# A change to a kernel

A Trainium2 kernel in Tile for eight cores. Each change is traced through the code before it is run; then its result is given, and at the end why.

## The inputs

From the reference program:

~~~python
kernel_name = 'mk_xattn_ffn_d2_seqx_r8_83f753'
~~~

The reference program's inputs, by name, type and shape, before any split over the cores:

~~~text
x: bfloat16 [8, 128, 512]
ctx_4096: bfloat16 [8, 128, 512]
L0_xattn_Wq: bfloat16 [512, 512]
L0_xattn_bq: bfloat16 [512]
L0_xattn_Wk: bfloat16 [512, 128]
L0_xattn_bk: bfloat16 [128]
L0_xattn_Wv: bfloat16 [512, 128]
L0_xattn_bv: bfloat16 [128]
L0_xattn_Wo: bfloat16 [512, 512]
L0_xattn_bo: bfloat16 [512]
L0_ffn_gate_w: bfloat16 [16, 512]
L0_ffn_bias: bfloat16 [16]
L0_ffn_Wg: bfloat16 [16, 256, 512]
L0_ffn_Wu: bfloat16 [16, 256, 512]
L0_ffn_Wd: bfloat16 [16, 512, 256]
L0_ffn_Sg: bfloat16 [256, 512]
L0_ffn_Su: bfloat16 [256, 512]
L0_ffn_Sd: bfloat16 [512, 256]
L1_xattn_Wq: bfloat16 [512, 4096]
L1_xattn_Wk: bfloat16 [512, 512]
L1_xattn_Wv: bfloat16 [512, 512]
L1_xattn_Wo: bfloat16 [4096, 512]
L1_ffn_weight: bfloat16 [512, 512]
L1_ffn_lora_A: bfloat16 [8, 512, 16]
L1_ffn_lora_B: bfloat16 [8, 16, 512]
L1_ffn_gw1: bfloat16 [32, 512]
L1_ffn_gb1: bfloat16 [32]
L1_ffn_ln_gamma: bfloat16 [32]
L1_ffn_ln_beta: bfloat16 [32]
L1_ffn_gw2: bfloat16 [8, 32]
L1_ffn_gb2: bfloat16 [8]
~~~

## The kernel

This version passes the check below. Parts that the changes do not touch are left out, as marked.

~~~python
import math
from concourse import mybir
from concourse.libnrt import PhysicalAddress, get_dma_mask_from_physical, logical_to_physical_core_id
from concourse.masks import make_identity
from concourse.kernels.custom_comms.mesh import tile_mesh_allgather_device, tile_mesh_alltoall_device
BF = mybir.dt.bfloat16
HF = mybir.dt.float16
F32 = mybir.dt.float32
ACT = mybir.ActivationFunctionType
ALU = mybir.AluOpType
AX = mybir.AxisListType
G8 = [list(range(8))]
ALLAX = ("core_a", "core_b", "hbm")
def input_shard_spec():
    return {
        "x": (ALLAX, None, None),
        "ctx_4096": (ALLAX, None, None),
        "L0_ffn_Wg": (ALLAX, None, None),
        "L0_ffn_Wu": (ALLAX, None, None),
        "L0_ffn_Wd": (ALLAX, None, None),
    }
def kernel(tc, ins, outs):
    nc = tc.nc
    out = outs[0]
    P = 128
    V, S, T, GP = nc.vector, nc.scalar, nc.tensor, nc.gpsimd
    with tc.tile_pool(name="w", bufs=1) as wp, tc.tile_pool(name="sb", bufs=1) as sb, \
            tc.tile_pool(name="wk", bufs=3) as wk, tc.psum_pool(name="ps", bufs=2) as ps:
        def load(name, shape, ap, dt=BF, tag=None, bufs=1):
            t = wp.tile(shape, dt, name=name, tag=tag or name, bufs=bufs)
            nc.sync.dma_start(out=t[:], in_=ap)
            return t
        def kview(ap):
            return ap.rearrange("(k p) n -> p k n", p=P)
        def bcast(name, ap, n):
            return load(name, [P, n], ap.rearrange("(o n) -> o n", o=1).to_broadcast([P, n]))
        x = load("x", [P, 512], ins["x"][0, :, :])
        warm = wp.tile([P, 4], F32, name="warm")
        nc.gpsimd.memset(warm[:], 0.0)
        rows = wp.tile([1, 1280], BF, name="rows")
        wq0 = sb.tile([P, 2, 4, 256], BF, name="wq0", tag="s4a")
        wq0v = kview(ins["L0_xattn_Wq"][:, :])
        nc.sync.dma_start(out=wq0[:, 0], in_=wq0v[:, :, 0:256])
        ctx = load("ctx", [P, 512], ins["ctx_4096"][0, :, :])
        wk0 = load("wk0", [P, 4, 128], kview(ins["L0_xattn_Wk"][:, :]))
        nc.sync.dma_start(out=wq0[:, 1], in_=wq0v[:, :, 256:512])
        wv0 = load("wv0", [P, 4, 128], kview(ins["L0_xattn_Wv"][:, :]))
        wo0 = sb.tile([P, 4, 512], BF, name="wo0", tag="s4b")
        nc.sync.dma_start(out=wo0[:], in_=kview(ins["L0_xattn_Wo"][:, :]))
        wg_r = load("wg_r", [P, 4, 512], ins["L0_ffn_Wg"].rearrange("e (c p) h -> p (e c) h", p=P), tag="raw4", bufs=3)
        wu_r = load("wu_r", [P, 4, 512], ins["L0_ffn_Wu"].rearrange("e (c p) h -> p (e c) h", p=P), tag="raw4", bufs=3)
        sg_r = load("sg_r", [P, 2, 512], kview(ins["L0_ffn_Sg"][:, :]))
        su_r = load("su_r", [P, 2, 512], kview(ins["L0_ffn_Su"][:, :]))
        sd_r = load("sd_r", [P, 4, 256], kview(ins["L0_ffn_Sd"][:, :]))
        gw_r = load("gw_r", [16, 512], ins["L0_ffn_gate_w"][:, :])
        gbias = bcast("gbias", ins["L0_ffn_bias"], 16)
        wd_r = load("wd_r", [P, 8, 256], ins["L0_ffn_Wd"].rearrange("e (c p) i -> p (e c) i", p=P), tag="raw4", bufs=3)
        wk1 = load("wk1", [P, 4, 512], kview(ins["L1_xattn_Wk"][:, :]))
        wv1 = wp.tile([P, 4, 512], BF, name="wv1")
        gw1_r = wp.tile([32, 512], BF, name="gw1_r")
        gw2_r = wp.tile([8, 33], BF, name="gw2_r")
        gb1 = wp.tile([P, 32], BF, name="gb1")
        lnp = wp.tile([32, 2], BF, name="lnp")
        w1_r = wp.tile([P, 4, 512], BF, name="w1_r", tag="raw4", bufs=3)
        la = wp.tile([P, 4, 8, 16], BF, name="la")
        lb = wp.tile([P, 512], BF, name="lb")
        def late_loads():
            nc.sync.dma_start(out=wv1[:], in_=kview(ins["L1_xattn_Wv"][:, :]))
            nc.sync.dma_start(out=gw1_r[:], in_=ins["L1_ffn_gw1"][:, :])
            nc.sync.dma_start(out=gw2_r[:, 0:32], in_=ins["L1_ffn_gw2"][:, :])
            nc.sync.dma_start(out=gw2_r[:, 32:33], in_=ins["L1_ffn_gb2"].rearrange("(p o) -> p o", o=1))
            nc.sync.dma_start(out=gb1[:], in_=ins["L1_ffn_gb1"].rearrange("(o n) -> o n", o=1).to_broadcast([P, 32]))
            nc.sync.dma_start(out=lnp[:, 0:1], in_=ins["L1_ffn_ln_gamma"].rearrange("(p o) -> p o", o=1))
            nc.sync.dma_start(out=lnp[:, 1:2], in_=ins["L1_ffn_ln_beta"].rearrange("(p o) -> p o", o=1))
            nc.sync.dma_start(out=w1_r[:], in_=kview(ins["L1_ffn_weight"][:, :]))
            for k in range(4):
                nc.sync.dma_start(out=la[:, k], in_=ins["L1_ffn_lora_A"][:, k * P:(k + 1) * P, :].rearrange("e p r -> p e r"))
            nc.sync.dma_start(out=lb[:], in_=ins["L1_ffn_lora_B"].rearrange("e r o -> (e r) o"))
        wq1 = wp.tile([P, 4, 4096], BF, name="wq1")
        wq1v = kview(ins["L1_xattn_Wq"][:, :])
        wo1 = wp.tile([P, 32, 512], BF, name="wo1")
        wo1v = kview(ins["L1_xattn_Wo"][:, :])
        ET = mybir.EngineType
        with tc.manual_schedule(engines={ET.PE, ET.Activation, ET.DVE}):
            for o, n_, nm_ in ((768, 512, "bq"), (512, 128, "bk"), (0, 512, "bo"), (640, 128, "bv")):
                nc.scalar.dma_start(out=rows[:, o:o + n_], in_=ins["L0_xattn_" + nm_].rearrange("(o n) -> o n", o=1))
                if nm_ == "bq":
                    S.activation(warm[:, 2:3], warm[:, 0:1], ACT.Exp)
            ones = wp.tile([P, P], HF, name="ones")
            V.memset(ones[:], 1.0)
            ident = wp.tile([P, P], BF, name="ident")
            make_identity(nc, ident[:])
            identh = wp.tile([P, P], HF, name="identh")
            make_identity(nc, identh[:])
            mhalf = wp.tile([P, 1], F32, name="mhalf")
            V.memset(mhalf[:], -0.5)
            onesb = wp.tile([P, P], BF, name="onesb")
            V.memset(onesb[:], 1.0)
            def mmt():
                return ps.tile([P, 512], F32, tag="mm", name="mm", bufs=2)
            def bigt():
                return ps.tile([P, 2, 512], F32, tag="big", name="big", bufs=2)
            def trt(dt=BF, tag="tr"):
                return ps.tile([P, 8, P], dt, tag=tag, name="tr", bufs=2 if tag == "mm" else 1)
            def vcopy(o, i):
                V.tensor_copy(o, i)
            def scopy(o, i):
                S.copy(o, i)
            def transposes(pairs_in, dest, eng, tag="tr"):
                dt = pairs_in[0].dtype
                t = trt(dt, tag)
                n = len(pairs_in)
                rows = pairs_in[0].shape[0]
                for i, a in enumerate(pairs_in):
                    T.transpose(t[:, i, 0:rows], a, (ident if dt == BF else identh)[0:rows, 0:rows])
                eng(dest, t[:, 0:n, 0:rows])
            def rstd(chunks, st=None, n=2, keep=None):
                if st is None:
                    n = len(chunks)
                    st = wk.tile([P, 2, 6], F32, tag="st", name="st")
                    for i, c in enumerate(chunks):
                        V.bn_stats(st[:, i, :], c)
                if keep:
                    mv = sb.tile([P, 2], F32, name=keep + "m")
                    rs = sb.tile([P, 1], F32, name=keep + "r")
                else:
                    mv = wk.tile([P, 2], F32, tag="mv", name="mv")
                    rs = wk.tile([P, 1], F32, tag="rs", name="rs")
                V.bn_aggr(mv[:], st[:, 0:n, :])
                V.tensor_scalar(mv[:, 1:2], mv[:, 1:2], 1e-5, None, ALU.add)
                GP.tensor_tensor(rs[:], mv[:, 1:2], mhalf[:], ALU.pow)
                return mv[:, 0:1], rs[:]
            def halves(t):
                return [t[:, 0:256], t[:, 256:512]]
            def ln_hi(src, chunks, name, st=None):
                m, r = rstd(chunks, st)
                t = sb.tile([P, 512], HF, name=name, tag="lnh")
                V.tensor_scalar(t[:], src, m, r, ALU.subtract, ALU.mult)
                return t, m, r
            def tr512(src, name, eng, ptag="tr", tag=None):
                d = sb.tile([P, 4, P], src.dtype, name=name, tag=tag or name)
                transposes([src[:, k * P:(k + 1) * P] for k in range(4)], d[:], eng, ptag)
                return d
            def warmup(n, o=None):
                o = bigt()[:, 0, :] if o is None else o
                c = o.shape[-1] // P
                for i in range(n):
                    T.matmul(o, ones[:], ones[:].unsqueeze(1).to_broadcast([P, c, P]), start=True, stop=True)
            wb = bigt()
            warmup(5, wb[:, 0, :])
            xT = tr512(x, "xT", scopy, tag="xT")
            m0, r0 = rstd([x[:]], keep="ln0")
            sml = sb.tile([P, 8], F32, name="sml")
            nm0, mr0, inv0, negm, rr = (sml[:, i:i + 1] for i in range(5))
            V.tensor_scalar(nm0, m0, -1.0, None, ALU.mult)
            kpad = sb.tile([P, 8, 32], HF, name="kpad")
            GP.memset(kpad[:], 0.0)
            GP.memset(kpad[:, :, 16:17], 1.0)
            qpad = [sb.tile([P, 4, 4, 32], HF, name=f"qpad{i}") for i in range(2)]
            for q in qpad:
                GP.memset(q[:], 0.0)
            vaug = sb.tile([P, 8, 17], HF, name="vaug")
            GP.memset(vaug[:, :, 16:17], 1.0)
            identf = wp.tile([P, P], F32, name="identf")
            make_identity(nc, identf[:])
            sel2 = wp.tile([2, 2, P], HF, name="sel2")
# ... lines 167 to 170 left out
            wsa = sb.tile([P, 4, 256], F32, name="wsa", tag="c4")
            wsb = sb.tile([P, 4], HF, name="wsb")
            GP.tensor_tensor(wsa[:], wo0[:, :, 0:256], wo0[:, :, 256:512], ALU.add)
            n_ = 128
            while n_ >= 1:
                GP.tensor_tensor(wsa[:, :, 0:n_] if n_ > 1 else wsb[:].unsqueeze(2), wsa[:, :, 0:n_], wsa[:, :, n_:2 * n_], ALU.add)
                n_ //= 2
            cs = [bigt(), bigt()]
            tq = [mmt(), mmt()]
            qT1 = []
            kT = sb.tile([P, 2, P], HF, name="kT")
            ctxT = None
            def gjd(ap):
                return ap.rearrange("p (j g d) -> p g j d", j=4, g=4)
            def qproj(hh):
                for k in range(4):
                    T.matmul(cs[hh][:, 0, 0:256], onesb[:], gjd(wq0[:, hh, k, :]), start=(k == 0), stop=(k == 3))
                for k in range(4):
                    T.matmul(tq[hh][:, 0:256], xT[:, k, :], gjd(wq0[:, hh, k, :]), start=(k == 0), stop=(k == 3))
            def qfix(hh):
                u = wk.tile([P, 256], F32, tag="sgl", name="qu", bufs=2)
                V.scalar_tensor_tensor(u[:], cs[hh][:, 0, 0:256], mr0, bqs[:, hh, :], ALU.mult, ALU.add)
                V.scalar_tensor_tensor(qpad[hh][:].rearrange("p g j d -> p (g j) d")[:, :, 0:16], tq[hh][:, 0:256].rearrange("p (a d) -> p a d", d=16), r0,
                                       u[:].rearrange("p (a d) -> p a d", d=16), ALU.mult, ALU.add)
            def qtrans(hh, eng, tag="tr"):
                qT = sb.tile([P, 4, P], HF, name=f"qT0{hh}")
                transposes([qpad[hh][:, g].rearrange("p a b -> p (a b)") for g in range(4)], qT[:], eng, tag)
                qT1.append(qT)
            warmup(1, wb[:, 0, :])
            bqs = sb.tile([P, 2, 256], F32, name="bqs", tag="fa")
            t = ps.tile([P, 512], F32, tag="aux", name="bqp", bufs=1)
            for hh in range(2):
                T.matmul(t[:, hh * 256:(hh + 1) * 256], onesb[0:1, :], gjd(rows[:, 768 + hh * 256:1024 + hh * 256]), start=True, stop=True)
            S.copy(bqs[:].rearrange("p h n -> p (h n)"), t[:])
            for k in range(4):
                T.matmul(cs[0][:, 0, 0:256], onesb[:], gjd(wq0[:, 0, k, :]), start=(k == 0), stop=(k == 3))
            V.scalar_tensor_tensor(mr0, m0, -1.0, r0, ALU.mult, ALU.mult)
            for k in range(4):
                T.matmul(tq[0][:, 0:256], xT[:, k, :], gjd(wq0[:, 0, k, :]), start=(k == 0), stop=(k == 3))
            ctxT = tr512(ctx, "ctxT", scopy)
            qfix(0)
            tk = ps.tile([P, 512], F32, tag="aux", name="tk", bufs=1)
            for o, w_ in ((0, wk0), (128, wv0)):
                T.matmul(tk[:, o:o + 128], onesb[0:1, :], rows[:, 512 + o:640 + o], start=True, stop=False)
                for k in range(4):
                    T.matmul(tk[:, o:o + 128], ctxT[:, k, :], w_[:, k, :], start=False, stop=(k == 3))
            S.copy(kpad[:, :, 0:16], tk[:, 0:128].rearrange("p (h d) -> p h d", h=8))
            S.copy(vaug[:, :, 0:16], tk[:, 128:256].rearrange("p (h d) -> p h d", h=8))
            qtrans(0, vcopy)
            transposes([kpad[:, h2 * 4:(h2 + 1) * 4, :].rearrange("p a b -> p (a b)") for h2 in range(2)], kT[:], scopy, "aux")
            qproj(1)
            qfix(1)
            V.reciprocal(inv0, r0)
            bos = sb.tile([1, 2], F32, name="bos")
            bosb = sb.tile([1, 1], HF, name="bosb")
            junk = sb.tile([1, 512], BF, name="junk", tag="y0")
            S.activation(junk[:], rows[:, 0:512], ACT.Copy, accum_out=bos[:, 0:1])
            S.copy(bosb[:], bos[:, 0:1])
            wgT = sb.tile([P, 4, 4, P], BF, name="wgT")
            wuT = sb.tile([P, 4, 4, P], BF, name="wuT")
            sgT = sb.tile([P, 2, 4, P], BF, name="sgT")
            suT = sb.tile([P, 2, 4, P], BF, name="suT")
            sdT = sb.tile([P, 2, 4, P], BF, name="sdT")
            wdT = sb.tile([P, 2, 2, 4, P], BF, name="wdT")
            gwT = sb.tile([P, 4, 16], F32, name="gwT")
            def wgu(r, d, ec, eng, tag="mm"):
                transposes([r[:, ec + a, k * P:(k + 1) * P] for a in range(2) for k in range(4)],
                           d[:, ec:ec + 2].rearrange("p a k i -> p (a k) i"), eng, tag)
            def wsd(r, d, eng, tag="mm"):
                transposes([r[:, hc, c * P:(c + 1) * P] for c in range(2) for hc in range(4)],
                           d.rearrange("p c h n -> p (c h) n"), eng, tag)
            mxs = [sb.tile([P, 4, 4], F32, name=f"mx{hh}") for hh in range(2)]
            qT2 = [sb.tile([P, 4, P], HF, name=f"qT2{hh}") for hh in range(2)]
            pT0 = sb.tile([P, 8, 512], HF, name="pT0", tag="A8")
            y0 = sb.tile([P, 512], HF, name="y0")
            y0T = sb.tile([P, 4, P], HF, name="y0T", tag="lnh")
            def S0(hh, hj):
                b = mmt()
                pr = slice(32 * hj, 32 * hj + 32)
                for g in range(4):
                    T.matmul(b[:, g * P:(g + 1) * P], qT1[hh][pr, g, :], kT[pr, hh, :], start=True, stop=True)
                V.tensor_reduce(mxs[hh][:, hj, :], b[:].rearrange("p (g k) -> p g k", g=4), AX.X, ALU.max)
            def NM0(hh, jp):
                js = slice(2 * jp, 2 * jp + 2)
                V.tensor_scalar(qpad[hh][:, :, js, 16], mxs[hh][:, js, :].rearrange("p j g -> p g j"), -1.0, None, ALU.mult)
            def TQ0(hh, jp):
                t = trt(HF)
                for g in range(4):
                    T.transpose(t[:, g, :], qpad[hh][:, g].rearrange("p a b -> p (a b)"), identh[:])
                pr = slice(64 * jp, 64 * jp + 64)
                S.copy(qT2[hh][pr], t[pr, 0:4, :])
            def ST0(hh, jp):
                b = bigt()
                for j2 in range(2):
                    hj = jp * 2 + j2
                    pr = slice(32 * hj, 32 * hj + 32)
                    T.matmul(b[:, j2, :], kT[pr, hh, :], qT2[hh][pr].rearrange("p a b -> p (a b)"), start=True, stop=True)
                h0 = hh * 4 + jp * 2
                S.activation(pT0[:, h0:h0 + 2, :], b[:], ACT.Exp, scale=0.25)
            def AV0(i):
                t = ps.tile([P, 512], F32, tag="tr", name="av0", bufs=1)
                for j2 in range(2):
                    for g in range(4):
                        n = j2 * 4 + g
                        T.matmul(t[:, n * 17:(n + 1) * 17], pT0[:, 2 * i + j2, g * P:(g + 1) * P], vaug[:, 2 * i + j2, :],
                                 start=True, stop=True)
                tv = t[:, 0:136].rearrange("p (i d) -> p i d", d=17)
                rc = wk.tile([P, 8], F32, tag="rc", name="rc")
                V.reciprocal(rc[:], tv[:, :, 16])
                V.tensor_tensor(y0[:, i * P:(i + 1) * P].rearrange("p (i d) -> p i d", d=16), tv[:, :, 0:16],
                                rc[:].unsqueeze(2).to_broadcast([P, 8, 16]), ALU.mult)
            def WO0(i):
                T.transpose(yt[:, 0, i, :], y0[:, i * P:(i + 1) * P], identh[:])
                V.tensor_copy(y0T[:, i, :], yt[:, 0, i, :])
                T.matmul(tm[:, 0:1], y0T[:, i, :], wsb[:, i:i + 1], start=False, stop=(i == 3))
                T.matmul(to[:], y0T[:, i, :], wo0[:, i, :], start=False, stop=(i == 3))
            def wgu2t(r):
                t = ps.tile([P, 2, 8, P], BF, tag="big", name="wt", bufs=2)
                for a in range(4):
                    for k in range(4):
                        T.transpose(t[:, a // 2, (a % 2) * 4 + k, :], r[:, a, k * P:(k + 1) * P], ident[:])
                return t
            def wgu2e(t, d, h2, eng):
                eng(d[:, 2 * h2:2 * h2 + 2].rearrange("p a k i -> p (a k) i"), t[:, h2])
            wm = ps.tile([P, 512], F32, tag="aux", name="wm", bufs=1)
            S0(0, 0)
            S0(0, 1)
            qtrans(1, scopy)
            NM0(0, 0)
            warmup(1, wm[:])
            S0(0, 2)
            S0(0, 3)
            TQ0(0, 0)
            NM0(0, 1)
            S0(1, 0)
            warmup(1, wm[:])
            ST0(0, 0)
            S0(1, 1)
            TQ0(0, 1)
            NM0(1, 0)
            S0(1, 2)
            warmup(1, wm[:])
            ST0(0, 1)
            S0(1, 3)
            TQ0(1, 0)
            NM0(1, 1)
            warmup(2, wm[:])
            ST0(1, 0)
            warmup(1, wm[:])
            TQ0(1, 1)
            warmup(1, wm[:])
            AV0(0)
            wm, to = mmt(), mmt()
            tm = ps.tile([P, 512], F32, tag="aux", name="tm", bufs=1)
            T.matmul(tm[:, 0:1], onesb[0:1, :], bosb[:], start=True, stop=False)
            T.matmul(to[:], onesb[0:1, :], rows[:, 0:512], start=True, stop=False)
            T.matmul(to[:], ident[:], x[:], start=False, stop=False)
            ST0(1, 1)
            AV0(1)
            warmup(2, wm[:])
            AV0(2)
            yt = ps.tile([P, 2, 8, P], HF, tag="big", name="yt", bufs=2)
            WO0(0)
            WO0(1)
            AV0(3)
            WO0(2)
            warmup(2, wm[:])
            WO0(3)
            warmup(2, wm[:])
            V.tensor_scalar(negm, tm[:, 0:1], -1.0 / 512, nm0, ALU.mult, ALU.add)
            xc = sb.tile([P, 512], HF, name="xc", tag="lnh")
            xhT = [sb.tile([P, 2, P], HF, name=f"xhT{i}") for i in range(2)]
            xall = [sb.tile([P, 8, 256], HF, name=f"xall{i}") for i in range(2)]
            rbo = sb.tile([P, P], HF, name="rbo")
            rball = sb.tile([P, 8, P], HF, name="rball")
            for half in range(2):
                hs = slice(half * 256, half * 256 + 256)
                V.tensor_scalar(xc[:, hs], to[:, hs], negm, r0, ALU.add, ALU.mult)
                transposes([xc[:, half * 256 + k * P:half * 256 + (k + 1) * P] for k in range(2)], xhT[half][:], scopy,
                           "aux" if half else "tr")
            transposes([gw_r[:, k * P:(k + 1) * P] for k in range(4)], gwT[:], scopy)
            tg = wgu2t(wg_r)
            with tc.collective(replica_groups=G8, shared_outs=[xall[0][:], xall[1][:], rball[:]], sems=3) as cc:
                for half in range(2):
                    cc.remote_dma_broadcast_einops(xall[half][:], xhT[half][:].rearrange("p k t -> p (k t)"), remote_sem=cc.sems[half],
                                                   repeat="R p f -> S p R f")
                m1, r1 = rstd([to[:]], keep="ln1")
                tu = wgu2t(wu_r)
                wgu2e(tu, wuT, 0, vcopy)
                wgu2e(tg, wgT, 0, scopy)
                V.tensor_tensor(rr, r1, inv0, ALU.mult)
                dg = sb.tile([P, P], HF, name="dg")
                V.tensor_scalar(dg[:], identh[:], rr, None, ALU.mult)
                t = mmt()
                T.matmul(t[:, 0:P], ones[:], dg[:], start=True, stop=True)
                S.copy(rbo[:], t[:, 0:P])
                cc.remote_dma_broadcast_einops(rball[:], rbo[:], remote_sem=cc.sems[2], repeat="R p f -> S p R f")
                for half in range(2):
# ... lines 369 to 372 left out
            xf = sb.tile([P, 512], F32, name="xf", tag="fa")
            V.tensor_scalar(xf[:], to[:], m1, r1, ALU.subtract, ALU.mult)
            wgu2e(tg, wgT, 1, scopy)
            t = ps.tile([P, 512], F32, tag="aux", name="xft", bufs=1)
            for k in range(4):
                T.transpose(t[:, k * P:(k + 1) * P], xf[:, k * P:(k + 1) * P], identf[:])
            wgu2e(tu, wuT, 1, vcopy)
            xfT = sb.tile([P, 4, P], F32, name="xfT", tag="fb")
            S.copy(xfT[:], t[:].rearrange("p (k n) -> p k n", k=4))
            x1 = sb.tile([P, 512], F32, name="x1", tag="f2", bufs=2)
            V.tensor_copy(x1[:], to[:])
            gb05 = sb.tile([P, 16], F32, name="gb05")
            V.tensor_scalar(gb05[:], gbias[:], 0.5, None, ALU.add)
            t = mmt()
            warmup(2, t[:])
            for k in range(4):
                T.matmul(t[:, 0:16], xfT[:, k, :], gwT[:, k, :], start=(k == 0), stop=(k == 3))
            th = wk.tile([P, 16], F32, tag="th", name="th")
            S.activation(th[:], t[:, 0:16], ACT.Tanh, scale=0.5)
            S.activation(warm[:, 0:1], th[:, 0:1], ACT.Silu)
            sc = sb.tile([P, 16], F32, name="sc")
            V.scalar_tensor_tensor(sc[:], th[:], 0.5, gb05[:], ALU.mult, ALU.add)
            m8 = wk.tile([P, 8], F32, tag="m8", name="m8")
            V.max(m8[:], sc[:])
            msk = sb.tile([P, 16], F32, name="msk")
            V.scalar_tensor_tensor(msk[:], sc[:], m8[:, 3:4], sc[:], ALU.is_ge, ALU.mult)
            den = wk.tile([P, 2], F32, tag="den", name="den")
            V.tensor_reduce(den[:, 0:1], m8[:, 0:4], AX.X, ALU.add)
            V.tensor_scalar(den[:, 0:1], den[:, 0:1], 1e-20, None, ALU.add)
            V.reciprocal(den[:, 1:2], den[:, 0:1])
            cw = sb.tile([P, 16], HF, name="cw")
            V.tensor_scalar(cw[:], msk[:], den[:, 1:2], None, ALU.mult)
            cwall = sb.tile([2, 8, P], HF, name="cwall")
            def send_cw():
                tt = trt(HF)
                T.transpose(tt[0:16, 0, :], cw[:], identh[:])
                cwT = sb.tile([16, P], HF, name="cwT")
                V.tensor_copy(cwT[:], tt[0:16, 0, :])
                tile_mesh_alltoall_device(tc, cwall[:], cwT[:], "R (S e) t -> S e R t", sizes={"S": 8}, replica_groups=G8)
                GP.tensor_copy(wq1[0:2, 0, 0:4096:1024], cwall[0:2, 0, 0:4])
                for j in range(4):
                    nc.sync.dma_start(out=wq1[:, :, j * 1024:(j + 1) * 1024], in_=wq1v[:, :, j * 1024:(j + 1) * 1024])
            kT1 = sb.tile([P, 4, 256], HF, name="kT1")
            v1 = sb.tile([P, 2, 512], HF, name="v1")
            def k1(srcT, c, eng):
                t = mmt()
                for j in range(4):
                    for k in range(4):
                        T.matmul(t[:, j * P:(j + 1) * P], wk1[:, k, j * P:(j + 1) * P], srcT[:, k, :],
                                 start=(k == 0), stop=(k == 3))
                eng(kT1[:, :, c * P:(c + 1) * P], t[:].rearrange("p (j n) -> p j n", j=4))
            def v1_(srcT, c, eng):
                t = mmt()
                for k in range(4):
                    T.matmul(t[:], srcT[:, k, :], wv1[:, k, :], start=(k == 0), stop=(k == 3))
                eng(v1[:, c, :], t[:])
            zs = sb.tile([P, 2, P], HF, name="zs")
            gs = sb.tile([P, 2, P], HF, name="gs")
            def shared_up():
                wgu(sg_r, sgT, 0, scopy, "aux")
                wgu(su_r, suT, 0, scopy, "tr")
                g_ = bigt()
                for i, w_ in enumerate((sgT, suT)):
                    for c in range(2):
                        for k in range(4):
                            T.matmul(g_[:, i, c * P:(c + 1) * P], w_[:, c, k, :], xhT[k // 2][:, k % 2, :], start=(k == 0), stop=(k == 3))
                V.tensor_tensor(gs[:], g_[:, 0, 0:256].rearrange("p (c n) -> p c n", c=2), rbo[:].unsqueeze(1).to_broadcast([P, 2, P]), ALU.mult)
                sgl = wk.tile([P, 512], HF, tag="sgl", name="sgl", bufs=2)
# ... lines 441 to 443 left out
            x1s = sb.tile([P, 512], F32, name="x1s", tag="f2", bufs=2)
            def shared_down():
                wsd(sd_r, sdT[:], scopy, "tr")
                t = mmt()
                for c in range(2):
                    T.matmul(t[:], zs[:, c, :], sdT[:, c].rearrange("p a b -> p (a b)"), start=(c == 0), stop=(c == 1))
                V.tensor_tensor(x1s[:], t[:], x1[:], ALU.add)
            cwb = sb.tile([P, 2, 1024], HF, name="cwb", tag="c4")
            zT = sb.tile([P, 4, 1024], HF, name="zT", tag="A8")
            obuf = [sb.tile([P, 8, 256], HF, name=f"obuf{i}", tag=("s4a", "s4b")[i]) for i in range(2)]
            xv = [a[:].rearrange("p r (k t) -> p r k t", k=2) for a in xall]
            zus = {}
            bg = {}
            def GUM(hf, ec, ks, between=None):
                if (hf, ec) not in bg:
                    bg[hf, ec] = bigt()
                b = bg[hf, ec]
                for w_, i in ((wgT, 0), (wuT, 1)):
                    for k in ks:
                        T.matmul(b[:, i, :], w_[:, ec, k, :], xv[k // 2][:, hf * 4:(hf + 1) * 4, k % 2, :],
                                 start=(k == 0), stop=(k == 3))
                    if between and i == 0:
                        between()
            def GUE(hf, ec):
                b = bg[hf, ec]
                gr = wk.tile([P, 1024], HF, tag="pr", name="gr", bufs=3)[:, 0:512]
                V.tensor_tensor(gr, b[:, 0, :], rball[:, hf * 4:(hf + 1) * 4, :].rearrange("p a b -> p (a b)"), ALU.mult)
                sgl = wk.tile([P, 512], HF, tag="sgl", name="sgl", bufs=2)
                S.activation(sgl[:], gr, ACT.Silu)
                zu = wk.tile([P, 512], HF, tag="zq", name="zu", bufs=4)
                V.tensor_tensor(zu[:], sgl[:], b[:, 1, :], ALU.mult)
                zus[hf, ec] = zu
            def GU(hf, ec, between=None):
                GUM(hf, ec, range(4), between)
                GUE(hf, ec)
            def Z(hf, ec):
                V.tensor_tensor(zT[:, ec, hf * 512:(hf + 1) * 512], zus[hf, ec][:], cwb[:, ec // 2, hf * 512:(hf + 1) * 512], ALU.mult)
            order = [(hf, ec) for hf in range(2) for ec in range(4)]
            def cwbc(h2):
                for e in range(2):
                    t = mmt()
                    T.matmul(t[:], sel2[:, e, :], cwall[:, h2 * 4:(h2 + 1) * 4, :].rearrange("p a b -> p (a b)"),
                             start=True, stop=True)
                    V.tensor_tensor(cwb[:, e, h2 * 512:(h2 + 1) * 512], t[:],
                                    rball[:, h2 * 4:(h2 + 1) * 4, :].rearrange("p a b -> p (a b)"), ALU.mult)
# ... lines 489 to 498 left out
            GU(0, 3)
            wsd(wd_r[:, 0:4], wdT[:, 0], scopy, "aux")
            cwbc(1)
            Z(0, 1)
            for i in range(4, 8):
# ... lines 504 to 507 left out
                if i == 5:
                    wsd(wd_r[:, 4:8], wdT[:, 1], scopy, "aux")
            Z(1, 2)
            Z(1, 3)
            oall = [sb.tile([P, 8, 256], HF, name=f"oall{i}") for i in range(2)]
            def down(half):
                for rp in range(4):
                    t = mmt()
                    for r in (2 * rp, 2 * rp + 1):
                        for ec in range(4):
                            T.matmul(t[:, (r % 2) * 256:(r % 2 + 1) * 256], zT[:, ec, r * P:(r + 1) * P],
                                     wdT[:, ec // 2, ec % 2, 2 * half:2 * half + 2].rearrange("p a b -> p (a b)"),
                                     start=(ec == 0), stop=(ec == 3))
                    (vcopy if rp % 2 else scopy)(obuf[half][:, 2 * rp:2 * rp + 2, :], t[:].rearrange("p (r n) -> p r n", r=2))
            down(0)
            down(1)
            with tc.collective(replica_groups=G8, shared_outs=[oall[0][:], oall[1][:]], sems=2) as cc:
# ... lines 525 to 527 left out
                for half in range(2):
                    cc.wait_inc(cc.sems[half], 16, acquire=[oall[half][:]])
            S.activation(warm[:, 1:2], obuf[1][:, 7, 0:1], ACT.Exp, scale=0.0)
            k1(ctxT, 0, scopy)
            x2 = sb.tile([P, 512], F32, name="x2", tag="f2", bufs=2)
            st2 = wk.tile([P, 2, 6], F32, tag="st", name="st")
            def x2sum(half):
                t = mmt()
                hs = slice(half * 256, half * 256 + 256)
                for r in range(8):
                    T.matmul(t[:, 0:256], identh[:], oall[half][:, r, :], start=(r == 0), stop=(r == 7))
                V.tensor_tensor(x2[:, hs], t[:, 0:256], x1s[:, hs], ALU.add)
                V.bn_stats(st2[:, half, :], x2[:, hs])
            x2sum(0)
            v1_(ctxT, 0, scopy)
            x2sum(1)
            tt = trt(BF)
# ... lines 545 to 547 left out
            gw1T = sb.tile([P, 4, 32], F32, name="gw1T")
            gw1b = sb.tile([P, 4, 32], BF, name="gw1b")
            gw2T = sb.tile([33, 8], F32, name="gw2T")
            ncs = sb.tile([P, 32], F32, name="ncs")
            lnpf = sb.tile([32, 2], F32, name="lnpf")
            S.copy(gw1b[:], tt[:, 0:4, 0:32])
            S.copy(gw1T[:], tt[:, 0:4, 0:32])
            S.copy(gw2T[:], tt[0:33, 4, 0:8])
            w1T = sb.tile([P, 4, 4, P], BF, name="w1T", tag="c4")
            for k in range(0, 4, 2):
                transposes([w1_r[:, oc, (k + a) * P:(k + a + 1) * P] for a in range(2) for oc in range(4)],
                           w1T[:, k:k + 2].rearrange("p a o n -> p (a o) n"), scopy, "aux" if k else "mm")
            t = ps.tile([P, 512], F32, tag="tr", name="cs", bufs=1)
            for k in range(4):
                T.matmul(t[:, 0:32], onesb[:], gw1b[:, k, :], start=(k == 0), stop=(k == 3))
            S.mul(ncs[:], t[:, 0:32], -1.0)
            S.copy(lnpf[:], lnp[:])
            GP.tensor_copy(wo1[0:1, 0:32:8, 0], oall[1][0:1, 0, 0:4])
            for j in range(4):
                nc.sync.dma_start(out=wo1[:, j * 8:(j + 1) * 8, :], in_=wo1v[:, j * 8:(j + 1) * 8, :])
            warmup(5)
            xn2, _, _ = ln_hi(x2[:], None, "xn2", st2)
            x2T = tr512(xn2, "x2T", vcopy)
            sc1 = 1.0 / math.sqrt(128.0)
            oT = sb.tile([P, 32, P], HF, name="oT", tag="A8")
            qTs, prs, pTs = {}, {}, {}
            def QT(i, eng):
                t = mmt()
                for h in range(4):
                    hd = i * 4 + h
                    for k in range(4):
                        T.matmul(t[:, h * P:(h + 1) * P], wq1[:, k, hd * P:(hd + 1) * P], x2T[:, k, :],
                                 start=(k == 0), stop=(k == 3))
                qTs[i] = sb.tile([P, 4, P], HF, name=f"qT1{i}",
                                 tag=("qpad0", "qpad1", "qT00", "qT01", "qT20", "qT21", "y0", "xT")[i])
                eng(qTs[i][:], t[:].rearrange("p (h t) -> p h t", h=4))
            bs = {}
            def SS(i):
                b = bigt()
                bs[i] = b[:].rearrange("p a (b n) -> p (a b) n", b=2)
                for h in range(4):
                    T.matmul(bs[i][:, h, :], qTs[i][:, h, :], kT1[:, i // 2, :], start=True, stop=True)
            def SM(i):
                mx1 = wk.tile([P, 4], F32, tag="mx1", name="mx1")
                V.tensor_reduce(mx1[:], bs[i], AX.X, ALU.max)
                nm = wk.tile([P, 4], F32, tag="nm", name="nm")
                V.tensor_scalar(nm[:], mx1[:], -sc1, None, ALU.mult)
                pr = wk.tile([P, 4, 256], HF, tag="pr", name="pr", bufs=3)
                ls = wk.tile([P, 4], F32, tag="ls", name="ls")
                prs[i] = pr, ls, nm
            def EX(i):
                pr, ls, nm = prs[i]
                for h in range(4):
                    S.activation(pr[:, h, :], bs[i][:, h, :], ACT.Exp, bias=nm[:, h:h + 1], scale=sc1, accum_out=ls[:, h:h + 1])
            def NO(i):
                pr, ls, _ = prs[i]
                rl = wk.tile([P, 4], F32, tag="rl", name="rl")
                V.reciprocal(rl[:], ls[:])
                if i >= 6:
                    for h in range(4):
                        V.tensor_scalar(pr[:, h, :], pr[:, h, :], rl[:, h:h + 1], None, ALU.mult)
                else:
                    GP.tensor_tensor(pr[:], pr[:], rl[:].unsqueeze(2).to_broadcast([P, 4, 256]), ALU.mult)
            def TR(i):
                if i < 7:
                    pTs[i] = sb.tile([P, 4, 2, P], HF, name=f"pTj{i}", tag=("sgT", "suT")[i % 2])
                    transposes([prs[i][0][:, h, c * P:(c + 1) * P] for h in range(4) for c in range(2)],
                               pTs[i][:].rearrange("p h c n -> p (h c) n"), vcopy)
                    return
                for p in range(2):
                    last.append(sb.tile([P, 2, 2, P], HF, name=f"pTl{p}", tag=("qpad0", "qpad1")[p]))
                    transposes([prs[i][0][:, 2 * p + h, c * P:(c + 1) * P] for h in range(2) for c in range(2)],
                               last[p][:].rearrange("p h c n -> p (h c) n"), scopy if p else vcopy, "mm" if p else "tr")
            def AV(i):
# ... lines 622 to 628 left out
                for p in range(2):
                    t = ps.tile([P, 512], F32, tag="tr", name="av", bufs=1) if p else mmt()
                    for c in range(2):
                        T.matmul(t[:, 0:256], v1[:, c, j * P:(j + 1) * P], last[p][:, :, c, :], start=(c == 0), stop=(c == 1))
                    oL.append(sb.tile([P, 2, P], HF, name=f"oL{p}", tag=("qT00", "qT01")[p]))
# ... lines 634 to 636 left out
            def WO(heads):
                if not wo_:
                    wo_.append(ps.tile([P, 512], F32, tag="aux", name="wo_", bufs=1))
                for hd in heads:
                    T.matmul(wo_[0][:], oT[:, hd, :], wo1[:, hd, :], start=(hd == 0), stop=(hd == 23))
            fin = [sb.tile([P, 4, 512], BF, name=f"fin{i}", tag=f"oall{i}") for i in range(2)]
# ... lines 643 to 676 left out
            x3p = sb.tile([P, 512], F32, name="x3p", tag="fa")
            V.tensor_tensor(x3p[:], wo_[0][:], x2[:], ALU.add)
            x3 = sb.tile([P, 512], F32, name="x3", tag="f2", bufs=2)
            tl = [bigt() for _ in range(2)]
            def WOL(heads, half):
                for hd in heads:
                    T.matmul(tl[half][:, 0, 0:256], oT[:, hd, :] if hd < 28 else oL[hd // 2 - 14][:, hd % 2, :], wo1[:, hd, half * 256:half * 256 + 256],
                             start=(hd == 24), stop=(hd == 31))
# ... lines 685 to 691 left out
            x3T = sb.tile([P, 4, P], F32, name="x3T", tag="fb")
            th_ = mmt()
            o_ = [bigt(), ps.tile([P, 512], F32, tag="aux", name="o1", bufs=1)]
# ... lines 695 to 705 left out
            h0 = sb.tile([P, 32], F32, name="h0")
            V.scalar_tensor_tensor(h0[:], ncs[:], m_, th_[:, 0:32], ALU.mult, ALU.add)
            h1 = sb.tile([P, 32], F32, name="h1")
            V.scalar_tensor_tensor(h1[:], h0[:], r_, gb1[:], ALU.mult, ALU.add)
            st = wk.tile([P, 2, 6], F32, tag="st", name="st")
            V.bn_stats(st[:, 0, :], h1[:])
            m, r = rstd(None, st, 1)
            yh = sb.tile([P, 512], HF, name="yh", tag="lnh")
# ... lines 714 to 721 left out
            h1T = sb.tile([33, P], F32, name="h1T")
# ... lines 723 to 729 left out
            tmpA = sb.tile([P, P], HF, name="tmpA")
            S.copy(tmpA[:], tA[:, 0:P])
            def main(half):
                for k in range(4):
                    T.matmul(ov[half], yhT[:, k, :], w1T[:, k, 2 * half:2 * half + 2].rearrange("p a b -> p (a b)"),
                             start=False, stop=False)
            main(0)
            m8b = sb.tile([P, 8], F32, name="m8b")
            V.max(m8b[:], gt[:, 0:8])
            dv = wk.tile([P, 4], F32, tag="dv", name="dv")
            V.tensor_tensor(dv[:, 0:1], m8b[:, 0:1], m8b[:, 1:2], ALU.subtract)
            mkx = sb.tile([P, 2, 8, 16], HF, name="mkx")
# ... lines 742 to 749 left out
            mkA = sb.tile([P, 2, P], HF, name="mkA")
            cnt = sb.tile([P, 2], F32, name="cnt")
            V.tensor_copy(cnt[:], t[:, 0:2])
            cntall = sb.tile([P, 8, 2], F32, name="cntall")
            tile_mesh_allgather_device(tc, cntall[:], cnt[:], "R p f -> S p R f", replica_groups=G8)
            V.tensor_tensor(mkA[:], mkx[:].rearrange("p q e r -> p q (e r)"), tmpA[:].unsqueeze(1).to_broadcast([P, 2, P]), ALU.mult)
            tmpB = sb.tile([P, 2, P], HF, name="tmpB")
# ... lines 757 to 761 left out
            ctot = wk.tile([P, 2], F32, tag="ctot", name="ctot")
            V.tensor_reduce(ctot[:], cntall[:].rearrange("p r q -> p q r"), AX.X, ALU.add)
            al = wk.tile([P, 2], F32, tag="al", name="al")
            V.tensor_scalar(al[:], ctot[:], 384.0, 0.5 / 16, ALU.is_le, ALU.mult)
            tb = [sb.tile([P, P], HF, name=f"tb{q}") for q in range(2)]
            V.tensor_scalar(tb[0][:], tp_[0][:, 0, :], al[:, 0:1], None, ALU.mult)
            S.mul(tb[1][:], tp_[1][:, 0, :], al[:, 1:2])
            x4 = sb.tile([P, 512], BF, name="x4", tag="qpad0")
# ... lines 770 to 788 left out
~~~

## The check

Each version is built for the chip and then run in the instruction-level simulator with its race detector on. The run must end, and the outputs must be finite and agree with the reference within bounds. A version can fail by a data race, a semaphore race, a deadlock, NaN or inf, wrong values, a read of memory that it has not written, or a refusal by the build. The simulator fills memory that was never written with NaN and refuses most reads of bytes that still belong to an earlier tile. Tile gives a tile its slot at its first write; tiles of one tag take their slots in the order in which the code first writes them, while other ready work may be reordered; a deadlock over slots is found when the kernel is built.

## Change 1, to the kernel above

~~~diff
--- before.py
+++ after.py
@@ -37,12 +37,13 @@
         x = load("x", [P, 512], ins["x"][0, :, :])
         warm = wp.tile([P, 4], F32, name="warm")
         nc.gpsimd.memset(warm[:], 0.0)
-        rows = wp.tile([1, 1280], BF, name="rows")
+        rows = wp.tile([1, 768], BF, name="rows")
         wq0 = sb.tile([P, 2, 4, 256], BF, name="wq0", tag="s4a")
         wq0v = kview(ins["L0_xattn_Wq"][:, :])
         nc.sync.dma_start(out=wq0[:, 0], in_=wq0v[:, :, 0:256])
         ctx = load("ctx", [P, 512], ins["ctx_4096"][0, :, :])
         wk0 = load("wk0", [P, 4, 128], kview(ins["L0_xattn_Wk"][:, :]))
+        bq = bcast("bq", ins["L0_xattn_bq"], 512)
         nc.sync.dma_start(out=wq0[:, 1], in_=wq0v[:, :, 256:512])
         wv0 = load("wv0", [P, 4, 128], kview(ins["L0_xattn_Wv"][:, :]))
         wo0 = sb.tile([P, 4, 512], BF, name="wo0", tag="s4b")
@@ -82,9 +83,9 @@
         wo1v = kview(ins["L1_xattn_Wo"][:, :])
         ET = mybir.EngineType
         with tc.manual_schedule(engines={ET.PE, ET.Activation, ET.DVE}):
-            for o, n_, nm_ in ((768, 512, "bq"), (512, 128, "bk"), (0, 512, "bo"), (640, 128, "bv")):
+            for o, n_, nm_ in ((512, 128, "bk"), (640, 128, "bv"), (0, 512, "bo")):
                 nc.scalar.dma_start(out=rows[:, o:o + n_], in_=ins["L0_xattn_" + nm_].rearrange("(o n) -> o n", o=1))
-                if nm_ == "bq":
+                if nm_ == "bk":
                     S.activation(warm[:, 2:3], warm[:, 0:1], ACT.Exp)
             ones = wp.tile([P, P], HF, name="ones")
             V.memset(ones[:], 1.0)
@@ -180,47 +181,40 @@
             qT1 = []
             kT = sb.tile([P, 2, P], HF, name="kT")
             ctxT = None
-            def gjd(ap):
-                return ap.rearrange("p (j g d) -> p g j d", j=4, g=4)
+            def csum(hh):
+                for k in range(4):
+                    T.matmul(cs[hh][:, 0, 0:256], onesb[:], wq0[:, hh, k, :], start=(k == 0), stop=(k == 3))
             def qproj(hh):
                 for k in range(4):
-                    T.matmul(cs[hh][:, 0, 0:256], onesb[:], gjd(wq0[:, hh, k, :]), start=(k == 0), stop=(k == 3))
-                for k in range(4):
-                    T.matmul(tq[hh][:, 0:256], xT[:, k, :], gjd(wq0[:, hh, k, :]), start=(k == 0), stop=(k == 3))
+                    T.matmul(tq[hh][:, 0:256], xT[:, k, :], wq0[:, hh, k, :], start=(k == 0), stop=(k == 3))
             def qfix(hh):
                 u = wk.tile([P, 256], F32, tag="sgl", name="qu", bufs=2)
-                V.scalar_tensor_tensor(u[:], cs[hh][:, 0, 0:256], mr0, bqs[:, hh, :], ALU.mult, ALU.add)
-                V.scalar_tensor_tensor(qpad[hh][:].rearrange("p g j d -> p (g j) d")[:, :, 0:16], tq[hh][:, 0:256].rearrange("p (a d) -> p a d", d=16), r0,
-                                       u[:].rearrange("p (a d) -> p a d", d=16), ALU.mult, ALU.add)
+                V.scalar_tensor_tensor(u[:], cs[hh][:, 0, 0:256], mr0, bq[:, hh * 256:(hh + 1) * 256], ALU.mult, ALU.add)
+                tv, uv = (a.rearrange("p (j g d) -> p g j d", j=4, g=4) for a in (tq[hh][:, 0:256], u[:]))
+                for g in range(4):
+                    V.scalar_tensor_tensor(qpad[hh][:, g, :, 0:16], tv[:, g], r0, uv[:, g], ALU.mult, ALU.add)
             def qtrans(hh, eng, tag="tr"):
                 qT = sb.tile([P, 4, P], HF, name=f"qT0{hh}")
                 transposes([qpad[hh][:, g].rearrange("p a b -> p (a b)") for g in range(4)], qT[:], eng, tag)
                 qT1.append(qT)
             warmup(1, wb[:, 0, :])
-            bqs = sb.tile([P, 2, 256], F32, name="bqs", tag="fa")
-            t = ps.tile([P, 512], F32, tag="aux", name="bqp", bufs=1)
-            for hh in range(2):
-                T.matmul(t[:, hh * 256:(hh + 1) * 256], onesb[0:1, :], gjd(rows[:, 768 + hh * 256:1024 + hh * 256]), start=True, stop=True)
-            S.copy(bqs[:].rearrange("p h n -> p (h n)"), t[:])
-            for k in range(4):
-                T.matmul(cs[0][:, 0, 0:256], onesb[:], gjd(wq0[:, 0, k, :]), start=(k == 0), stop=(k == 3))
+            csum(0)
+            ctxT = tr512(ctx, "ctxT", scopy, "aux")
             V.scalar_tensor_tensor(mr0, m0, -1.0, r0, ALU.mult, ALU.mult)
-            for k in range(4):
-                T.matmul(tq[0][:, 0:256], xT[:, k, :], gjd(wq0[:, 0, k, :]), start=(k == 0), stop=(k == 3))
-            ctxT = tr512(ctx, "ctxT", scopy)
+            qproj(0)
             qfix(0)
             tk = ps.tile([P, 512], F32, tag="aux", name="tk", bufs=1)
-            for o, w_ in ((0, wk0), (128, wv0)):
+            def kv0(o, w_):
                 T.matmul(tk[:, o:o + 128], onesb[0:1, :], rows[:, 512 + o:640 + o], start=True, stop=False)
                 for k in range(4):
                     T.matmul(tk[:, o:o + 128], ctxT[:, k, :], w_[:, k, :], start=False, stop=(k == 3))
+            kv0(0, wk0)
             S.copy(kpad[:, :, 0:16], tk[:, 0:128].rearrange("p (h d) -> p h d", h=8))
-            S.copy(vaug[:, :, 0:16], tk[:, 128:256].rearrange("p (h d) -> p h d", h=8))
-            qtrans(0, vcopy)
+            qtrans(0, scopy)
+            csum(1)
             transposes([kpad[:, h2 * 4:(h2 + 1) * 4, :].rearrange("p a b -> p (a b)") for h2 in range(2)], kT[:], scopy, "aux")
             qproj(1)
             qfix(1)
-            V.reciprocal(inv0, r0)
             bos = sb.tile([1, 2], F32, name="bos")
             bosb = sb.tile([1, 1], HF, name="bosb")
             junk = sb.tile([1, 512], BF, name="junk", tag="y0")
@@ -292,62 +286,66 @@
                 return t
             def wgu2e(t, d, h2, eng):
                 eng(d[:, 2 * h2:2 * h2 + 2].rearrange("p a k i -> p (a k) i"), t[:, h2])
-            wm = ps.tile([P, 512], F32, tag="aux", name="wm", bufs=1)
             S0(0, 0)
             S0(0, 1)
             qtrans(1, scopy)
             NM0(0, 0)
-            warmup(1, wm[:])
+            tk = ps.tile([P, 512], F32, tag="aux", name="tk", bufs=1)
+            kv0(128, wv0)
+            S.copy(vaug[:, :, 0:16], tk[:, 128:256].rearrange("p (h d) -> p h d", h=8))
             S0(0, 2)
+            TQ0(0, 0)
             S0(0, 3)
-            TQ0(0, 0)
             NM0(0, 1)
+            wm = ps.tile([P, 512], F32, tag="aux", name="wm", bufs=1)
+            ST0(0, 0)
             S0(1, 0)
-            warmup(1, wm[:])
-            ST0(0, 0)
+            TQ0(0, 1)
             S0(1, 1)
-            TQ0(0, 1)
             NM0(1, 0)
-            S0(1, 2)
             warmup(1, wm[:])
             ST0(0, 1)
+            S0(1, 2)
+            TQ0(1, 0)
             S0(1, 3)
-            TQ0(1, 0)
             NM0(1, 1)
-            warmup(2, wm[:])
+            warmup(1, wm[:])
             ST0(1, 0)
             warmup(1, wm[:])
             TQ0(1, 1)
             warmup(1, wm[:])
+            ST0(1, 1)
             AV0(0)
             wm, to = mmt(), mmt()
             tm = ps.tile([P, 512], F32, tag="aux", name="tm", bufs=1)
             T.matmul(tm[:, 0:1], onesb[0:1, :], bosb[:], start=True, stop=False)
             T.matmul(to[:], onesb[0:1, :], rows[:, 0:512], start=True, stop=False)
             T.matmul(to[:], ident[:], x[:], start=False, stop=False)
-            ST0(1, 1)
             AV0(1)
-            warmup(2, wm[:])
+            warmup(1, wm[:])
             AV0(2)
             yt = ps.tile([P, 2, 8, P], HF, tag="big", name="yt", bufs=2)
             WO0(0)
+            warmup(1, wm[:])
             WO0(1)
+            warmup(1, wm[:])
             AV0(3)
             WO0(2)
-            warmup(2, wm[:])
             WO0(3)
-            warmup(2, wm[:])
+            warmup(3, wm[:])
             V.tensor_scalar(negm, tm[:, 0:1], -1.0 / 512, nm0, ALU.mult, ALU.add)
+            nmr = sml[:, 5:6]
+            V.tensor_scalar(nmr, negm, r0, None, ALU.mult)
             xc = sb.tile([P, 512], HF, name="xc", tag="lnh")
             xhT = [sb.tile([P, 2, P], HF, name=f"xhT{i}") for i in range(2)]
             xall = [sb.tile([P, 8, 256], HF, name=f"xall{i}") for i in range(2)]
             rbo = sb.tile([P, P], HF, name="rbo")
             rball = sb.tile([P, 8, P], HF, name="rball")
+            V.tensor_scalar(xc[:, 0:256], to[:, 0:256], negm, r0, ALU.add, ALU.mult)
+            S.activation(xc[:, 256:512], to[:, 256:512], ACT.Identity, scale=r0, bias=nmr)
             for half in range(2):
-                hs = slice(half * 256, half * 256 + 256)
-                V.tensor_scalar(xc[:, hs], to[:, hs], negm, r0, ALU.add, ALU.mult)
-                transposes([xc[:, half * 256 + k * P:half * 256 + (k + 1) * P] for k in range(2)], xhT[half][:], scopy,
-                           "aux" if half else "tr")
+                transposes([xc[:, half * 256 + k * P:half * 256 + (k + 1) * P] for k in range(2)], xhT[half][:],
+                           scopy if half else vcopy, "aux" if half else "tr")
             transposes([gw_r[:, k * P:(k + 1) * P] for k in range(4)], gwT[:], scopy)
             tg = wgu2t(wg_r)
             with tc.collective(replica_groups=G8, shared_outs=[xall[0][:], xall[1][:], rball[:]], sems=3) as cc:
~~~

### Trace

1. The diff, in order.
 - `rows` shrinks from 1280 to 768 columns.
 - `bq` is a new [P,512] bf16 tile in pool `wp`, filled by a broadcast DMA on sync.
 - The scalar-queue loads become bk, bv, bo. The Exp warm-up moves to the bk trip.
 - `gjd`, the bias matmul and `bqs` (tag `fa`) go. `csum` is split out of `qproj`. `qfix` permutes on its DVE output instead.
 - `ctxT` transposes through tag `aux`. `kv0` is split into a K part and a V part. `qtrans(0)` evacuates on ScalarE.
 - `V.reciprocal(inv0, r0)` is deleted.
 - A second `tk` tile, tag `aux`, carries V. The warm-ups and the calls of S0, TQ0 and ST0 are reordered.
 - `nmr = sml[:, 5:6]` is new. The second half of `xc` is made by ScalarE. The `xhT[0]` evacuation moves to DVE.

2. `rows`: the loads write 512:640, 640:768 and 0:512. The readers are `rows[:, 512 + o:640 + o]` with o = 0 and 128, giving 512:640 and 640:768, and `rows[:, 0:512]` for `junk` and `to`. Nothing printed reads 768 and up, since the bqp matmul is removed. Space per partition: `rows` goes from 2560 to 1536 bytes, `bq` adds 1024, so the net is 0. Tag `fa` keeps 2048 bytes for `xf`.

3. `bq` indexing. `bcast("bq", ..., 512)` writes all 512 columns on 128 partitions; `qfix` reads `bq[:, hh * 256:(hh + 1) * 256]`, that is 0:256 and 256:512. It is a bf16 SBUF operand beside the PSUM operand `cs[hh]`, so one tensor comes from PSUM. The same holds for the second op: `tv` is PSUM and `uv` is SBUF. All start at partition 0.

4. Does the permutation survive? Before, the PE streamed wq0 in (g, j, d) order, so column g·64+j·16+d held source j·64+g·16+d. Now `tq` is in natural order and `tv[:, g]` takes offset g·16, j step 64, d step 1, shape [P,4,16]. For g=0 it writes `qpad[hh][:, 0, :, 0:16]` from 0, 64, 128, 192. For g=2 the starts are 32, 96, 160, 224; for g=3 they are 48, 112, 176, 240. The u terms use the same view, and the column sums and bias are natural as well. The values match.

5. PSUM slots, `big` (2): `wb`, `cs[0]`, `cs[1]`. `cs[1]` is first written in `csum(1)`, after the last `warmup(1, wb...)`. `mm` (2): `tq[0]`, `tq[1]`, then S0's tiles. S0(0,0) needs `tq[0]`, whose last reader is qfix(0), earlier in DVE order. Neither chain closes on itself.

6. PSUM `aux` (1 slot), in first-write order: ctxT transposes, tk, kT transposes, second tk, wm, tm. Each predecessor's last reader (the scopy to ctxT, the kpad copy, the kT copy, the vaug copy) is written before the next tile's first PE write. `wm` is bound after the vaug copy and before the ST0(0,0) call, and is first written by the warm-up before ST0(0,1). Its last use on `aux` is before `wm, to = mmt(), mmt()`. So `tm` can take the slot.

7. Does `kv0(128, wv0)` write the right tile? `kv0` reads `tk` from the enclosing scope at call time. At the second call `tk` is the new tile, and `vaug` is copied from its columns 128:256. Each group opens with start=True. In the first tile only 0:128 is written and read. vaug is finished before AV0(0).

8. Reordered attention. TQ0(0,0) follows NM0(0,0), copies rows 0:64 and needs j=0,1 only; S0(0,0) and S0(0,1) filled those maxima. TQ0(0,1) follows NM0(0,1), which follows S0(0,2) and S0(0,3). TQ0(1,0) follows NM0(1,0), with S0(1,0) and S0(1,1) done. TQ0(1,1) follows NM0(1,1). Each ST0 follows its TQ0. ST0(1,1) before AV0(0) uses `big`: ST0(1,0)'s predecessor is evacuated by Exp, so a slot returns. AV0(2) and AV0(3) read pT0 heads 4 to 7, written by ST0(1,0) and ST0(1,1). The order holds.

9. `xc`: `nmr` = negm·r0, and Identity(r0·to + nmr) equals (to + negm)·r0. Scale and bias are [P,1] F32 in SBUF; ScalarE may read PSUM. The DVE read of `to[:, 0:256]` and the ACT read of `to[:, 256:512]` hit one bank; the Trainium skill's PSUM page says that reads against reads by two engines collide even at different columns. Both are accesses to one tile and Tile serializes same-bank pairs of two engines, so the collision does not occur. `sml` has 8 columns: 0 to 4 were named and column 5 is free. `nmr` is written before it is read. `xhT` evacuations to DVE and ACT use `tr` and `aux` separately; `aux` waits for `tm`, whose last reader is the `negm` op.

10. Warm-ups in the WO0 region write `wm`, an mm slot of its own, so their start=True does not touch the banks of `to` or `tm`. The groups there stay intact.

11. The deleted `V.reciprocal(inv0, r0)`: who writes `inv0` now? It is `sml[:, 2:3]`. Writers of `sml` in the printed new code are `nm0` (column 0), `mr0` (column 1), `negm` (3), `rr` (4) and `nmr` (5). No added line writes column 2, and no memset covers `sml`. The reader remains: `V.tensor_tensor(rr, r1, inv0, ALU.mult)` inside the collective block. Lines 167 to 170 and 369 to 372 are not printed; the latter come after the read, and the former stand in the `sel2` setup. Nothing printed shows a writer there, and a second reciprocal would have made the removed one redundant.

12. Following it on: `sml` is new storage in a bufs=1 pool with its own tag, so column 2 was never written and holds NaN. `rr` becomes NaN, `dg = identh * rr` is NaN throughout (0·NaN is NaN), `T.matmul(t[:, 0:P], ones[:], dg[:])` fills `rbo` with NaN, and it is broadcast to `rball` on all cores. The gates, `cwb` and the shared branch all multiply by these. The first wrong event is the read itself.

13. Weighing: steps 2 to 10 show no earlier failure, no slot cycle and no order fault. The orphaned read of `inv0` occurs on every schedule and every core. It is a read of never-written bytes, with NaN following at once, so the forecast is a failure by an unwritten read, with NaN as its near alternative label.

Verdict before the run: it reads memory that it has not written, or goes out of bounds (chance of passing: 4 in 100).

### Result

The version read memory that it had not written, or went out of bounds.

~~~text
concourse.bass_interp.WorkerFailure: Worker process crashed during simulation: 1 (exit code 1), 2 (exit code 1), 3 (exit code 1), 8 (exit code 1)
Worker 1 raised RuntimeError: Attempt to read data for sbuf tensor sml_194 (id: 43) accessed memory that's uninitialized
(The other workers' errors are in this exception's `raised`, and on stderr.)
~~~

## Trying a fix

Step 11 of the trace found this fault. The message names `sml_194`, the tile `sml`; its column 2 is `inv0`, whose only printed writer, `V.reciprocal(inv0, r0)`, the change deleted, while `V.tensor_tensor(rr, r1, inv0, ALU.mult)` still reads it. The repair has to write `inv0` after `r0` and before that read.

~~~diff
--- before.py
+++ after.py
@@ -216,4 +216,5 @@
             qproj(1)
             qfix(1)
+            V.reciprocal(inv0, r0)
             bos = sb.tile([1, 2], F32, name="bos")
             bosb = sb.tile([1, 1], HF, name="bosb")
~~~

The reciprocal again fills column 2 of `sml` from `r0`, which `rstd` wrote long before, and `rr` reads it far later in VectorE order. It takes no new slot, PSUM bank or space. The remaining risk is a second fault that the early stop hid, in the reordered attention, the `aux` chain or the ScalarE half of `xc`; the trace's steps 2 to 10 count these and find none, so a pass is likely. Chance of passing: 88 in 100.

The patched version passed the check.

The run confirms that column 2 of `sml` was the missing write and that the early stop hid no second failure on the simulator; the patched version was not run on a chip. The patch cures the fault. It restores one deleted line and leaves the rest of the change in place. It could also stand anywhere in VectorE order between `r0` and the `rr` multiply.

## Why change 1 failed

The rule comes from the check: a VectorE read of bytes that were never written is refused, whatever is done with them later. Before the change the reciprocal stood ahead of the multiply in VectorE order and protected it.

A chip would be harmed too, by the code's dataflow: column 2 would hold whatever bytes were there, and `rr` scales all that is built from `rball` on every core. The chip was not run.

The trace in hindsight. The forecast of the failure was right. Step 11 decided it by listing the `sml` columns written. One inexact statement: step 1 says that `qfix` "permutes on its DVE output", but the permuted views `tv` and `uv` are its inputs, as step 4 has it. Step 5's list "`big` (2): `wb`, `cs[0]`, `cs[1]`" leaves out the tiles of `ST0` and `yt`; step 8 takes them up only in part. Step 11 rested partly on left-out lines 167 to 170; the failing run and the pass of the patched version bear out that they do not write column 2.

To carry over. When a change removes an instruction, search for every later read of its output under that name, here a column slice of a shared small tile, and list the writers of each column.
